# Halving the chunk size of the opening layer-norm, transpose and router pipeline (16 to 8 tiles), with the weight loads and splits moved to later chunk numbers

A Trainium2 kernel in raw Bass, reviewed for correctness before it was run.

## The reference

~~~python
import numpy as np
import jax
import jax.numpy as jnp
def _softmax(x, axis=-1):
    return jax.nn.softmax(x, axis=axis)
def _gelu(x):
    return jax.nn.gelu(x, approximate=True)
def _silu(x):
    return jax.nn.silu(x)
def _sigmoid(x):
    return jax.nn.sigmoid(x)
def _layernorm(x, axis=-1, eps=1e-05):
    m = jnp.mean(x, axis=axis, keepdims=True)
    v = jnp.var(x, axis=axis, keepdims=True)
    return (x - m) / jnp.sqrt(v + eps)
def _scatter_add(tgt, idx, src, axis=0):
    return tgt.at[idx].add(src)
def _segment_sum(src, seg, n):
    return jax.ops.segment_sum(src, seg, n)
kernel_name = 'mk_prb_d1_jaxref_r8_73d949'
def setup_inputs(seed: int=0):
    np.random.seed(seed)
    _w = jnp.asarray
    def _L0_attn_setup():
        import jax, jax.numpy as jnp
        import numpy as np
        from math import sqrt
        ROPE_BASE = 6000.0
        def _rope_tables(seq_len, rope_dim, dtype):
            inv_freq = 1.0 / ROPE_BASE ** (jnp.arange(0, rope_dim, 2, dtype=jnp.float32) / rope_dim)
            t = jnp.arange(seq_len, dtype=jnp.float32)
            freqs = jnp.outer(t, inv_freq)
            emb = jnp.concatenate([freqs, freqs], axis=-1)
            return (jnp.cos(emb).astype(dtype), jnp.sin(emb).astype(dtype))
        def _rotate_half(x):
            x1, x2 = jnp.split(x, 2, axis=-1)
            return jnp.concatenate([-x2, x1], axis=-1)
        key = jax.random.key(seed)
        k1, k2, k3 = jax.random.split(key, 3)
        B, S, D = (2, 256, 128)
        H, DK = (16, 64)
        x = jax.random.normal(k1, (B, S, D), dtype=jnp.float32)
        W_qkv = jax.random.normal(k2, (3, H, DK, D), dtype=jnp.float32) * 0.02
        W_o = jax.random.normal(k3, (D, H * DK), dtype=jnp.float32) * 0.02
        return {'x': x, 'W_qkv': W_qkv, 'W_o': W_o}
    _L0_attn_in = _L0_attn_setup()
    def _L0_ffn_setup():
        import jax, jax.numpy as jnp
        import numpy as np
        TOP_K = 2
        key = jax.random.key(seed)
        ks = jax.random.split(key, 5)
        B, T, D, F, E = (2, 256, 128, 512, 8)
        x = jax.random.normal(ks[0], (B, T, D), dtype=jnp.float32)
        router_w = jax.random.normal(ks[1], (D, E + 1), dtype=jnp.float32) * 0.02
        router_b = jax.random.normal(ks[2], (E + 1,), dtype=jnp.float32) * 0.02
        w1 = jax.random.normal(ks[3], (E, D, F), dtype=jnp.float32) * 0.02
        w2 = jax.random.normal(ks[4], (E, F, D), dtype=jnp.float32) * 0.02
        return {'x': x, 'router_w': router_w, 'router_b': router_b, 'w1': w1, 'w2': w2}
    _L0_ffn_in = _L0_ffn_setup()
    _d = {'L0_attn_x': _L0_attn_in['x'], 'L0_attn_W_qkv': _L0_attn_in['W_qkv'], 'L0_attn_W_o': _L0_attn_in['W_o'], 'L0_ffn_router_w': _L0_ffn_in['router_w'], 'L0_ffn_router_b': _L0_ffn_in['router_b'], 'L0_ffn_w1': _L0_ffn_in['w1'], 'L0_ffn_w2': _L0_ffn_in['w2']}
    _x0 = _d['L0_attn_x']
    _d['L0_attn_x'] = jax.random.normal(jax.random.fold_in(jax.random.key(seed), 1), (32, 256, 128), dtype=_x0.dtype)
    del _x0
    return _d
def reference(L0_attn_x, L0_attn_W_qkv, L0_attn_W_o, L0_ffn_router_w, L0_ffn_router_b, L0_ffn_w1, L0_ffn_w2):
    def _L0_attn_ref(x, W_qkv, W_o):
        import jax, jax.numpy as jnp
        import numpy as np
        from math import sqrt
        ROPE_BASE = 6000.0
        def _rope_tables(seq_len, rope_dim, dtype):
            inv_freq = 1.0 / ROPE_BASE ** (jnp.arange(0, rope_dim, 2, dtype=jnp.float32) / rope_dim)
            t = jnp.arange(seq_len, dtype=jnp.float32)
            freqs = jnp.outer(t, inv_freq)
            emb = jnp.concatenate([freqs, freqs], axis=-1)
            return (jnp.cos(emb).astype(dtype), jnp.sin(emb).astype(dtype))
        def _rotate_half(x):
            x1, x2 = jnp.split(x, 2, axis=-1)
            return jnp.concatenate([-x2, x1], axis=-1)
        B, S, D = x.shape
        _, H, DK, _ = W_qkv.shape
        rope_dim = DK // 2
        qkv = jnp.einsum('bsm,qhdm->bqhsd', x, W_qkv)
        cos, sin = _rope_tables(S, rope_dim, x.dtype)
        qk = qkv[:, :2, :, :, :rope_dim]
        qk_rot = qk * cos + _rotate_half(qk) * sin
        qkv = qkv.at[:, :2, :, :, :rope_dim].set(qk_rot)
        Q, K, V = (qkv[:, 0], qkv[:, 1], qkv[:, 2])
        scores = jnp.einsum('bhqd,bhkd->bhqk', Q, K)
        causal = jnp.triu(jnp.ones((S, S), dtype=bool), k=1)
        scores = jnp.where(causal, -jnp.inf, scores) / sqrt(DK)
        attn = jax.nn.softmax(scores, axis=-1)
        out = jnp.einsum('bhqk,bhkd->bhqd', attn, V)
        out = out.transpose(0, 2, 1, 3).reshape(B, S, H * DK)
        return jnp.einsum('bsh,dh->bsd', out, W_o)
    def _L0_ffn_ref(x, router_w, router_b, w1, w2):
        import jax, jax.numpy as jnp
        import numpy as np
        TOP_K = 2
        E = w1.shape[0]
        logits = x @ router_w + router_b
        probs = jax.nn.softmax(logits, axis=-1)
        top_v, top_i = jax.lax.top_k(probs, TOP_K)
        gates = jnp.sum(jax.nn.one_hot(top_i, E + 1, dtype=x.dtype) * top_v[..., None], axis=-2)
        h = jax.nn.gelu(jnp.einsum('btd,edf->ebtf', x, w1), approximate=False)
        y = jnp.einsum('ebtf,efd->ebtd', h, w2)
        out = jnp.einsum('bte,ebtd->btd', gates[..., :E], y) + gates[..., E:] * x
        return out
    x = L0_attn_x
    xn = _layernorm(x, axis=-1)
    x = x + _L0_attn_ref(xn, L0_attn_W_qkv, L0_attn_W_o) + _L0_ffn_ref(xn, L0_ffn_router_w, L0_ffn_router_b, L0_ffn_w1, L0_ffn_w2)
    return x
_drawn_inputs = setup_inputs
def setup_inputs(seed=0):
    import zlib
    import numpy as np
    out = dict(_drawn_inputs(seed))
    spreads = {}
    factors = {'L0_ffn_router_b': 4.64,
     'L0_ffn_w1': 5.693,
     'L0_ffn_w2': 5.602,
     'L0_attn_W_qkv': 2.808,
     'L0_attn_W_o': 2.831}
    for name, (base, spread) in spreads.items():
        noise = np.random.default_rng([zlib.crc32(name.encode()), seed]).standard_normal(out[name].shape)
        drawn = base * np.exp(spread * noise) if base else spread * noise
        out[name] = jnp.asarray(drawn.astype(out[name].dtype))
    for name, factor in factors.items():
        out[name] = (out[name] * factor).astype(out[name].dtype)
    return out
~~~

## The kernel before

This version passed the check below.

Parts that the change does not touch are left out, as marked.

~~~python
from contextlib import ExitStack
import concourse.bass as bass
from concourse import mybir
F32 = mybir.dt.float32
F16 = mybir.dt.float16
I16 = mybir.dt.int16
I32 = mybir.dt.int32
ALU = mybir.AluOpType
ACT = mybir.ActivationFunctionType
AX = mybir.AxisListType
P = 128
B, SEQ, D = 32, 256, 128
H, DK = 16, 64
ROPE = DK // 2
E, F = 8, 512
NT = B * SEQ // P
TPS = SEQ // P
GRP = 4
NG = H // GRP
FB = F // P
TOP = 2
MID = B // 2
PER = NT // MID
EARLY = 4
ET = 2 * P
MAX_T = NT * P // ET
TILES = TOP * NT * P // ET + E
SPARE = P
ROWS = SPARE + TILES * ET
BODY = 4
BITS = E.bit_length() - 1
BACKS = 4
LC = 16
NL = NT // LC
LQ = LC // 4
W_SCALE = 64.0
UNSCALE = 1.0 / W_SCALE
EPS = 1e-5
MASKED = 3.0e38
PW = P + 2 * P
PROLOGUE = [("rest", 0), ("rest", 1), ("rope", 0), ("rope", 1), ("rest", 2), ("rest", 3), ("rope", 2), ("rope", 3),
            ("v_low", 0), ("v_low", 1)]
PAIRS = H // 2
OPENERS = ((0, "rope", 0), (0, "rest", 0), (1, "rope", 1), (1, "rest", 1), (2, "v_high", 0), (2, "rest", 2),
           (3, "rope", 2), (3, "v_high", 1), (4, "rope", 3), (4, "rest", 3))
USUAL = ((0, "rope", 1), (0, "rest", 2), (1, "rope", 2), (1, "rest", 3), (2, "rope", 3), (2, "v_high", 0),
         (4, "v_high", 1))
AHEAD = ((5, "rest", 0), (6, "rope", 0), (7, "rest", 1))
OUTPUT_OF = {0: (5, 1), 1: (3, 2)}
LAST_OUTPUT = 6
VALUES = ((6, "v_low", 0), (7, "v_low", 1))
PJ_BANKS = 2
ROPES = 4
STACKED = 16
LO_HI = ((1, 0), (0, 1), (0, 0))
MIX_AT = 3
EARLY_AT = ((), (0, 1), (2, 3), (), (), (), (), ())
T_LAG, PV_LAG, OUT_LAG, INV_LAG, SPLIT_LAG, BACK_LAG = 1, 2, 2, 3, 4, 2
DVE_TURNED = (2, 4, 6, 8)
QUAD = 4
OUTPUTS = 3
SUMS = 2 * QUAD
OPENING, FORMER, TURN, REOPEN, LATTER, FINAL = range(6)
FILLS = (OPENING, REOPEN)
def plan(b):
    nearer, further = b + 1 < B, b + 2 < B and b != MID - 1
    opening = b in (0, MID)
    steps = [(p, kind, j, b + 2) for p, kind, j in AHEAD if further]
    steps += [(p, kind, j, b if kind == "v_high" else b + 1)
              for p, kind, j in (OPENERS if opening else USUAL) if nearer or kind == "v_high"]
    for t, (p, back) in OUTPUT_OF.items():
        if b % MID >= back:
            steps.append((p, "y", t, b - back))
    if b in (MID - 1, B - 1):
        steps.append((LAST_OUTPUT, "y", 1, b - 1))
    steps += [(p, kind, j, b + 1) for p, kind, j in VALUES if nearer]
    return sorted(steps, key=lambda step: step[0])
UNITS = [(None, None, kind, j, 0) for kind, j in PROLOGUE]
for _b in range(B):
    UNITS += [(_b, s, kind, j, of) for s, kind, j, of in plan(_b)]
    if _b in (MID - 1, B - 1):
        UNITS += [(_b, PAIRS, "y", t, _b) for t in range(TPS)]
def sends_until(into, tile, n):
    return sum(1 for t in range(tile + 1) for k in range(TOP) if (t, k) < (tile, n) and sent_into(t, k) == into)
def sent_into(tile, n):
    return n if tile >= PER else 0
def attention_and_experts(nc, x, wqk, wvo, rw, rb, experts, tables, sorted_x, sorted_y, out):
    with ExitStack() as ctx:
        def sb(name, shape, dt):
            return ctx.enter_context(nc.sbuf_tensor(name, shape, dt))
        def sem(name):
            return ctx.enter_context(nc.semaphore(name))
        acc = sb("acc", [P, NT, D], F32)
        xnT_hi = sb("xnT_hi", [P, NT * P], F16)
        xnT_lo = sb("xnT_lo", [P, NT * P], F16)
        wqk_hi = sb("wqk_hi", [P, 16, P], F16)
        wqk_lo = sb("wqk_lo", [P, 16, P], F16)
        wvo_hi = sb("wvo_hi", [P, 2, H * DK], F16)
        wvo_lo = sb("wvo_lo", [P, 2, H * DK], F16)
        wv_hi, wv_lo = wvo_hi[:, 0, :], wvo_lo[:, 0, :]
        wo_hi, wo_lo = (w[:, 1, :].rearrange("p (j d) -> p j d", j=8) for w in (wvo_hi, wvo_lo))
        rw_f = sb("rw_f", [P, E + 1], F32)
        rw_hi = sb("rw_hi", [P, E + 1], F16)
        rw_lo = sb("rw_lo", [P, E + 1], F16)
        rb_all = sb("rb_all", [P, E + 1], F32)
        gates = sb("gates", [P, NT, TOP], F32)
        slots = sb("slots", [P, NT, TOP], I32)
# ... lines 108 to 176 left out
        bank = [ctx.enter_context(nc.psum_tensor(f"bank{i}", [P, 512], F32)) for i in range(8)]
        PJ, SC, TP = bank[0:2], bank[2:4], bank[4:6]
        PV = [b[:, 0:SEQ] for b in bank[6:8]]
        INV = [b[:, SEQ:2 * SEQ] for b in bank[6:8]]
        LG = bank[6:8]
        XB, HB, YB = bank[0:2], bank[2:6], bank[6:8]
# ... lines 183 to 188 left out
        mean_done, squared, var_done, rstd_done, xn_done = (sem(n) for n in ("mean_done", "squared", "var_done", "rstd_done", "xn_done"))
        xT_ready, xT_hi, xT_done, logits_ready, exp_logits = (sem(n) for n in ("xT_ready", "xT_hi", "xT_done", "logits_ready", "exp_logits"))
        logits_done, mixed = sem("logits_done"), sem("mixed")
        cleared, held_ready, behind_ready, routed, owned = (sem(n) for n in ("cleared", "held_ready", "behind_ready", "routed", "owned"))
        send_ready, cleared_second, rows_joined = sem("send_ready"), sem("cleared_second"), sem("rows_joined")
        sent = [sem("sent_first"), sem("sent_second")]
        pj_ready = sem("pj_ready")
        rest_hi, rest_lo = sem("rest_hi"), sem("rest_lo")
        turn_done, rope_sum, rope_hi = (sem(n) for n in ("turn_done", "rope_sum", "rope_hi"))
        q_rope_lo, k_rope_lo = sem("q_rope_lo"), sem("k_rope_lo")
        v_ready = sem("v_ready")
        q_stacked = [sem(f"q_stacked{r}") for r in range(GRP)]
        k_stacked = [sem(f"k_stacked{r}") for r in range(GRP)]
        s_ready, s_masked, exp_done, inv_done, t_ready, pv_done = (sem(n) for n in (
            "s_ready", "s_masked", "exp_done", "inv_done", "t_ready", "pv_done"))
        inv_hi, inv_ready, inv_turned = (sem(n) for n in ("inv_hi", "inv_ready", "inv_turned"))
        t_out = [sem("t_out_dve"), sem("t_out_act")]
        o_out, o_scaled, o_hi, o_done = sem("o_out"), sem("o_scaled"), sem("o_hi"), sem("o_done")
        y_done = sem("y_done")
        xs_in = [sem(f"xs_in{i}") for i in range(BODY)]
        xs_ready, xs_high, xs_done = (sem(n) for n in ("xs_ready", "xs_high", "xs_done"))
        h_ready, h_gelu, h_hi, h_hi_act, h_lo, y2_ready, y2_done = (sem(n) for n in (
            "h_ready", "h_gelu", "h_hi", "h_hi_act", "h_lo", "y2_ready", "y2_done"))
        ys_out = [sem(f"ys_out{i}") for i in range(2)]
        gathered = [sem(f"gathered{i}") for i in range(BACKS)]
        combined, stored = sem("combined"), sem("stored")
        block = ctx.enter_context(nc.Block())
        MADE = 6
        ZEROED = 3 + E + 1 + 3
        sorted_x2 = nc.dram_tensor("sorted_x2_dram", (ROWS, D), F32, kind="Internal").ap()
        x_tiles = x.rearrange("b (t p) d -> p (b t) d", p=P)
        out_tiles = out.rearrange("b (t p) d -> p (b t) d", p=P)
        def head_rows(unit, c):
            g = 8 * (unit // 2) + 4 * (c // 2) + 2 * (unit % 2)
            dims = slice(c % 2 * 16, c % 2 * 16 + 16)
            return raw_qk[:, g:g + 2, :].rearrange("p g (r n) -> p r g n", r=GRP)[:, :, :, dims]
        WQK = [(4 * unit + c, head_rows(unit, c)) for unit in range(4) for c in range(4)]
        def by_head(w):
            return w.rearrange("p (r g n) -> p r g n", r=GRP, g=2)
        def evicted(b, s):
            before = sum(1 for turned in DVE_TURNED if turned <= s)
            return (t_out[0], 4 * b + before) if s in DVE_TURNED else (t_out[1], 12 * b + s + 1 - before)
        def past(b, p, lag):
            return (b, p - lag) if p >= lag else None if b in (0, MID) else (b - 1, p - lag + PAIRS)
        def former_samples(body):
            body(0, 0, OPENING)
            for b in range(1, MID - 1):
                body(b, b % 2, FORMER)
            body(MID - 1, 1, TURN)
        def latter_samples(body):
            body(MID, 0, REOPEN)
            for b in range(MID + 1, B - 1):
                body(b, b % 2, LATTER)
            body(B - 1, 1, FINAL)
        def units_at(b, p):
            return [(kind, j, of, u, PJ[u % PJ_BANKS]) for u, (at, period, kind, j, of) in enumerate(UNITS) if (at, period) == (b, p)]
        def due(b, p, lag):
            then = past(b, p, lag)
            return units_at(*then) if then else []
        def parts(kind, j):
            of, first_c = q_part if j < 2 else k_part, 0 if kind == "rope" else 2
            return [of[:, first_c:first_c + 2, l, j % 2, :] for l in range(2)]
        def both(psum):
            return psum[:].rearrange("p (c t) -> p c t", c=2)
        def read_out(kind, j, of):
            return {"rest": (rest_lo, 4 * of + j + 1), "rope": (turn_done, ROPES * of + j + 1), "v_low": (v_ready, 4 * of + j + 1),
                    "v_high": (v_ready, 4 * of + j + 3), "y": (y_done, 2 * of + j + 1)}[kind]
        def bank_free(u):
            _, _, kind, j, of = UNITS[u - PJ_BANKS]
            return read_out(kind, j, of)
        @block.sync
        def _(sp):
            for i in range(NL):
                sp.dma_start(acc[:, i * LC:(i + 1) * LC, :], x_tiles[:, i * LC:(i + 1) * LC, :]).then_inc(x_in[i], 16)
                if i == 1:
                    sp.dma_start(raw_qk.rearrange("p g n -> p (g n)"), wqk[:, 0:16 * P]).then_inc(wqk_in, 16)
            sp.dma_start(raw_vo, wvo).then_inc(wvo_in, 16)
            def clear(rows, done):
                pair = rows.rearrange("(k p) d -> p k d", p=P)
                for i in range(4):
                    n = ROWS // P // 4
                    at, k = i * n, n if i < 3 else ROWS // P - 3 * n
                    sp.dma_start(pair[:, at:at + k, :], zero_rows.unsqueeze(1).broadcast_to([P, k, D])).then_inc(done, 16)
            sp.wait_ge(zeroed, ZEROED)
            clear(sorted_x, cleared)
            sp.dma_start(sorted_y[0:SPARE, :], zero_rows).then_inc(cleared, 16)
            clear(sorted_x2, cleared_second)
            def load_expert(e):
                sp.dma_start(raw_e[e], experts[:, e * 2 * F:(e + 1) * 2 * F]).then_inc(raw_in[e], 16)
            def stack(of, to, done, r):
                sp.dma_start(to[:, r, :, :, :].rearrange("p l u n -> p (l u n)"),
                             of[32 * r:32 * r + 32, :, :, :, :].rearrange("p c l u n -> p c (l u n)")).then_inc(done[r], 16)
            def stack_q(n, parity):
                sp.wait_ge(rest_lo, 4 * n + 2)
                sp.wait_ge(q_rope_lo, 2 * n + 2)
                for r in range(GRP):
                    stack(q_part, q_stack[parity], q_stacked, r)
            def stack_k(n, parity):
                sp.wait_ge(rest_lo, 4 * n + 4)
                sp.wait_ge(k_rope_lo, 2 * n + 2)
                for r in range(GRP):
                    stack(k_part, k_stack[parity], k_stacked, r)
            stack_q(0, 0)
            stack_k(0, 0)
            sp.wait_ge(split, 3)
            for e in range(EARLY):
                load_expert(e)
            def sample(b, parity, at):
                if at == OPENING:
                    sp.wait_ge(owned, 1)
                if at != FINAL:
                    stack_q(b + 1, 1 - parity)
                    stack_k(b + 1, 1 - parity)
                if at == TURN:
                    for r in range(GRP):
                        sp.wait_ge(q_stacked[r], STACKED * (b + 2))
                        sp.wait_ge(k_stacked[r], STACKED * (b + 2))
                    for e in range(EARLY, E):
                        load_expert(e)
                if at in (REOPEN, LATTER, FINAL):
                    store_former(b)
                if b >= MID + 2:
                    store_own(b - 2)
            def store_former(b):
                u = b - MID
                sp.wait_ge(combined, TOP * PER * u + TOP * TPS)
                tiles_at = slice(TPS * u, TPS * u + TPS) if isinstance(u, int) else bass.ds(TPS * u, TPS)
                sp.dma_start(out_tiles[:, tiles_at, :], acc[:, tiles_at, :]).then_inc(stored, 16)
            def store_own(b):
                sp.wait_ge(y_done, TPS * b + TPS)
                tiles_at = slice(TPS * b, TPS * b + TPS) if isinstance(b, int) else bass.ds(TPS * b, TPS)
                sp.dma_start(out_tiles[:, tiles_at, :], acc[:, tiles_at, :]).then_inc(stored, 16)
            former_samples(sample)
            def load(i, k):
                at = SPARE + i * ET
                for rows, to in ((sorted_x, xs), (sorted_x2, xs_second)):
                    tile = rows[at:at + ET, :] if isinstance(i, int) else rows[bass.ds(at, ET), :]
                    sp.dma_start(to[k], tile.rearrange("(k p) d -> p k d", p=P)).then_inc(xs_in[k], 16)
            for n in range(TOP):
                sp.wait_ge(sent[n], 16 * sends_until(n, NT, 0))
            sp.wait_ge(exp_done, H * MID)
            sp.wait_ge(y_done, TPS * (MID - 1))
            for i in range(BODY):
                load(i, i)
            def body(n, last):
                for k in range(BODY):
                    i = BODY * n + k
                    if not last:
                        sp.wait_ge(xs_ready, i + 1)
# ... lines 338 to 350 left out
        def _(pool):
# ... lines 352 to 377 left out
            for i in range(NL):
                ts = slice(i * LC, (i + 1) * LC)
                pool.wait_ge(var_done, i + 1)
                nc.gpsimd.tensor_tensor(rstd[:, ts], variance[:, ts], half[:, ts], ALU.pow).then_inc(rstd_done, 1)
# ... lines 382 to 431 left out
                    pool.wait_ge(routed, 1)
                for t in range(TPS):
                    at = b * TPS + t
                    a, scale, add = acc[:, at, :], mix_scale[:, at:at + 1], mix_add[:, at:at + 1]
                    last = nc.gpsimd.tensor_scalar(a, a, scale, add, ALU.mult, ALU.add)
                last.then_inc(mixed, 1)
            def join_rows(i, k):
                pool.wait_ge(xs_in[k], 32 * (i // BODY) + 32)
                nc.gpsimd.tensor_tensor(xs[k], xs[k], xs_second[k], ALU.add).then_inc(rows_joined, 1)
            def gather(b, k):
                u = b - MID
                tile, n = (TPS * u if k < 4 else TPS * b) + k % 4 // TOP, k % TOP
                if not (u == 0 and k < BACKS):
                    pool.wait_ge(combined, TOP * PER * u + k - BACKS + 1)
                nc.gpsimd.indirect_dma_start(
                    out=stage[:, k % BACKS, :], out_offset=None, in_=sorted_y[0:ROWS, :],
                    in_offset=bass.IndirectOffsetOnAxis(ap=slots[:, tile, n:n + 1], axis=0)).then_inc(gathered[k % BACKS], 16)
            pool.wait_ge(routed, 1)
            pool.wait_ge(cleared, 16 * 5)
            def sample(b, parity, at):
                for p in range(PAIRS):
                    then = past(b, p, SPLIT_LAG)
                    if then:
                        o_split(8 * then[0] + then[1], then[1], then[0] % 2)
                    for kind, j, of, u, psum in due(b, p, 2):
                        if kind == "rope" and j < 2:
                            q_rope_low(j, of)
                    if b < MID:
                        if p % TOP == 0:
                            normalise_row(b, p // TOP)
                        send(b, p)
                    else:
                        gather(b, p)
                    for kind, j, of, u, psum in units_at(b, p):
                        if kind == "rope":
                            rope_add(j, of)
                    if p == MIX_AT:
                        if b >= MID:
                            mix(b)
                        elif b > 0:
                            mix(b - 1)
            def rest_of(b):
                if b == MID - 1:
                    mix(b)
                for p in range(PAIRS - SPLIT_LAG, PAIRS):
                    o_split(8 * b + p, p, b % 2)
            former_samples(sample)
            rest_of(MID - 1)
            for i in range(TILES):
                join_rows(i, i % BODY)
            for done in ys_out:
                pool.wait_ge(done, 16 * TILES // 2)
            latter_samples(sample)
            rest_of(B - 1)
        @block.scalar
        def _(act):
            def raw(dst, src):
                nc.scalar.activation(dst, src, ACT.Copy, scale=W_SCALE).then_inc(raw_hi, 1)
            def square(i):
                act.wait_ge(mean_done, i + 1)
                for t in range(LC):
                    at = i * LC + t
                    last = nc.scalar.activation(xn[i % 2][:, t, :], acc[:, at, :], ACT.Square, bias=neg_mean[:, at:at + 1],
                                                accum_out=squares[:, at:at + 1])
                last.then_inc(squared, 1)
            def xT_high(i):
                for q in range(LQ):
                    n = i * LQ + q
                    act.wait_ge(xT_ready, n + 1)
                    nc.scalar.activation(xnT_hi[:, n * 512:(n + 1) * 512], bank[n % 4][:], ACT.Copy).then_inc(xT_hi, 1)
            for i in range(NL):
                square(i)
                if i >= 1:
                    xT_high(i - 1)
                if i == 1:
                    act.wait_ge(const_in, 96)
                    raw(rw_hi[:], rw_f[:])
                    act.wait_ge(wqk_in, 16)
                    for at, of in WQK:
                        last = nc.scalar.activation(by_head(wqk_hi[:, at, :]), of, ACT.Copy, scale=W_SCALE)
                    last.then_inc(raw_hi, 1)
                if i == 2:
                    act.wait_ge(wvo_in, 16)
                    raw(wvo_hi[:].rearrange("p k n -> p (k n)"), raw_vo)
            xT_high(NL - 1)
            def rest_high(j, u, psum, m, staged_before):
                if staged_before:
                    if j % 2 == 0:
                        for done in (q_stacked if j < 2 else k_stacked):
                            act.wait_ge(done, STACKED * m)
                act.wait_ge(pj_ready, u + 1)
                nc.scalar.activation(parts("rest", j)[0], both(psum), ACT.Copy,
                                     scale=-UNSCALE / 8 if j < 2 else UNSCALE).then_inc(rest_hi, 1)
            def rope_high(j, m):
                act.wait_ge(rope_sum, ROPES * m + j + 1)
                nc.scalar.activation(parts("rope", j)[0], roped[j % 2], ACT.Copy).then_inc(rope_hi, 1)
            def v_copy(kind, t, u, psum, done):
                if done is not None:
                    act.wait_ge(pv_done, done)
                act.wait_ge(pj_ready, u + 1)
                at = 0 if kind == "v_low" else 512
                nc.scalar.activation(v_sb[:, t, at:at + 512], psum[:], ACT.Copy, scale=UNSCALE).then_inc(v_ready, 1)
            for n, (kind, j) in enumerate(PROLOGUE):
                if kind == "rest":
                    rest_high(j, n, PJ[n % PJ_BANKS], 0, False)
                elif kind == "rope":
                    rope_high(j, 0)
                else:
                    v_copy(kind, j, n, PJ[n % PJ_BANKS], None)
                if n == 1:
                    act.wait_ge(logits_done, 1)
                    nc.scalar.activation(prob, logit, ACT.Exp).then_inc(exp_logits, 1)
            def split_high(e):
                act.wait_ge(raw_in[e], 16)
                nc.scalar.activation(w_hi[:, e, :, :], raw_e[e].rearrange("p (k f) -> p k f", k=2),
                                     ACT.Copy, scale=W_SCALE).then_inc(raw_hi, 1)
            for e in range(EARLY):
                split_high(e)
            def t_evict(G, s):
                act.wait_ge(t_ready, G + 1)
                if not (isinstance(G, int) and G < 4):
                    act.wait_ge(pv_done, G - 3)
                nc.scalar.activation(probsT[:, s % 4, :], TP[s % 2][:, 0:PW], ACT.Copy).then_inc(t_out[1], 1)
            def o_copy(J, j):
                act.wait_ge(inv_turned, J + 1)
                if J >= OUTPUTS:
                    act.wait_ge(o_done, J - OUTPUTS + 1)
                nc.scalar.activation(o_whole[:, J % OUTPUTS, :], PV[j % 2], ACT.Copy).then_inc(o_out, 1)
            def exps(b, s, at_first):
                G = 16 * b + s
                act.wait_ge(s_masked, G + 1)
                if not (at_first and s < 4):
                    act.wait_ge(t_ready, G - 3)
                if not (at_first and s < SUMS) and s % QUAD == 0:
                    act.wait_ge(inv_done, G // QUAD - 1)
                for t, (at, w) in enumerate(((0, P), (P, 2 * P))):
                    last = nc.scalar.activation(probs[:, s % 4, at:at + w], masked[:, s % 4, at:at + w], ACT.Exp,
                                                bias=neg_max[:, s % 4, t:t + 1], scale=-1.0,
                                                accum_out=total[:, s % SUMS, t:t + 1])
                last.then_inc(exp_done, 1)
            def sample(b, parity, at):
                for p in range(PAIRS):
                    turned(past(b, p, OUT_LAG))
                    then = past(b, p, INV_LAG)
                    if then:
                        o_copy(8 * then[0] + then[1], then[1])
                    for s in (2 * p, 2 * p + 1):
                        exps(b, s, at == OPENING)
                    for kind, j, of, u, psum in units_at(b, p):
                        if kind == "rest":
                            rest_high(j, u, psum, of, True)
                        elif kind in ("v_low", "v_high"):
                            v_copy(kind, j, u, psum, 16 * of - 8 if kind == "v_low" else None if at == OPENING else 16 * of)
                    for kind, j, of, u, psum in due(b, p, 1):
                        if kind == "rope":
                            rope_high(j, of)
# ... lines 588 to 606 left out
            def xs_part(i, k):
                act.wait_ge(xs_ready, i + 1)
                if not (isinstance(i, int) and i < 2):
                    act.wait_ge(h_ready, 2 * i - 2)
                nc.scalar.activation(xs_hi[k % 2], XB[k % 2][:, 0:ET], ACT.Copy).then_inc(xs_high, 1)
            def output(i, k, first):
                act.wait_ge(y2_ready, i + 1)
                if not first:
                    act.wait_ge(ys_out[k % 2], 16 * (i // 2) if isinstance(i, int) else 8 * (i - k % 2))
                nc.scalar.activation(ys[k % 2].rearrange("p k d -> p (k d)"), YB[k % 2][:, 0:ET], ACT.Copy).then_inc(y2_done, 1)
            def body(n, first, last):
                for k in range(BODY):
                    i = BODY * n + k
                    if not (last and k == BODY - 1):
                        xs_part(i + 1, k + 1)
                    for j in range(2):
                        act.wait_ge(h_ready, 2 * i + j + 1)
                        if not (first and k < 2):
                            act.wait_ge(h_lo, 2 * i + j - 3)
                        nc.scalar.activation(hid[k % 2 * 2 + j], HB[k % 2 * 2 + j][:], ACT.Gelu, scale=UNSCALE).then_inc(h_gelu, 1)
                    act.wait_ge(h_gelu, 2 * i + 2)
                    if not (first and k < 2):
                        act.wait_ge(y2_ready, i - 1)
                    nc.scalar.activation(hid_hi[k % 2][:, 2:4, :].rearrange("p f t -> p (f t)"), hid[k % 2 * 2 + 1],
                                         ACT.Copy).then_inc(h_hi_act, 1)
                    if not (first and k == 0):
                        output(i - 1, (k - 1) % BODY, first and k <= 2)
            xs_part(0, 0)
            body(0, True, False)
            with act.Fori(1, TILES // BODY - 1) as n:
                body(n, False, False)
            body(TILES // BODY - 1, False, True)
            nc.scalar.activation(warm[:], rstd[:, 0:1], ACT.Exp, scale=0.0)
            output(TILES - 1, BODY - 1, False)
            latter_samples(sample)
            rest_of(B - 1, FINAL)
        @block.vector
        def _(dve):
            steps = [0]
            def step(ins):
                steps[0] += 1
                ins.then_inc(dv, 1)
                dve.wait_ge(dv, steps[0])
            def low(dst, src, hi, n):
                dve.wait_ge(raw_hi, n)
                return nc.vector.scalar_tensor_tensor(dst, src, W_SCALE, hi, ALU.mult, ALU.subtract)
            def xT_low(i):
                for q in range(LQ):
                    n = i * LQ + q
                    dve.wait_ge(xT_hi, n + 1)
                    nc.vector.tensor_tensor(xnT_lo[:, n * 512:(n + 1) * 512], bank[n % 4][:],
                                            xnT_hi[:, n * 512:(n + 1) * 512], ALU.subtract).then_inc(xT_done, 1)
            def means(i):
                ts = slice(i * LC, (i + 1) * LC)
                dve.wait_ge(x_in[i], 16)
                step(nc.vector.reduce_sum(mix_add[:, ts], acc[:, ts, :], axis=AX.X))
                nc.vector.tensor_scalar(neg_mean[:, ts], mix_add[:, ts], -1.0 / D, None, ALU.mult).then_inc(mean_done, 1)
            def normalise(i):
                ts = slice(i * LC, (i + 1) * LC)
                dve.wait_ge(squared, i + 1)
                nc.vector.tensor_scalar(variance[:, ts], squares[:, ts], 1.0 / D, EPS, ALU.mult, ALU.add).then_inc(var_done, 1)
                if i >= 1:
                    xT_low(i - 1)
                dve.wait_ge(rstd_done, i + 1)
                for t in range(LC):
                    at = i * LC + t
                    last = nc.vector.tensor_scalar(xn[i % 2][:, t, :], acc[:, at, :], neg_mean[:, at:at + 1], rstd[:, at:at + 1],
                                                   ALU.add, ALU.mult)
                last.then_inc(xn_done, 1)
            means(0)
            for i in range(NL):
                if i + 1 < NL:
                    means(i + 1)
                normalise(i)
                if i == 1:
                    low(rw_lo[:], rw_f[:], rw_hi[:], 1).then_inc(split, 1)
                    for at, of in WQK:
                        hi, lo = by_head(wqk_hi[:, at, :]), by_head(wqk_lo[:, at, :])
                        for h in range(2):
                            last = low(lo[:, :, h, :], of[:, :, h, :], hi[:, :, h, :], 2)
                    last.then_inc(split, 1)
            low(wvo_lo[:].rearrange("p k n -> p (k n)"), raw_vo, wvo_hi[:].rearrange("p k n -> p (k n)"), 3).then_inc(split, 1)
            xT_low(NL - 1)
            best, key = variance, mix_add[:]
            def per_expert(v):
                return v.unsqueeze(2).broadcast_to([P, NT, E + 1])
            def router_logits():
                dve.wait_ge(logits_ready, 1)
                bias = rb_all[:].unsqueeze(1).broadcast_to([P, NT // 2, E + 1])
                for i in range(2):
                    last = nc.vector.scalar_tensor_tensor(
                        logit[:, i * NT // 2:(i + 1) * NT // 2, :],
                        LG[i][:, 0:NT // 2 * (E + 1)].rearrange("p (t e) -> p t e", e=E + 1),
                        UNSCALE, bias, ALU.mult, ALU.add)
                step(last)
                step(nc.vector.reduce_max(best, logit, axis=AX.X))
                nc.vector.tensor_tensor(logit, logit, per_expert(best), ALU.subtract).then_inc(logits_done, 1)
            def router_shares():
                dve.wait_ge(exp_logits, 1)
                step(nc.vector.reduce_sum(best, prob, axis=AX.X))
                step(nc.vector.reciprocal(key, best))
                step(nc.vector.tensor_tensor(prob, prob, per_expert(key), ALU.mult))
            def router_best(n, pick):
                ranks = rank[:].unsqueeze(1).broadcast_to([P, NT, E + 1])
                step(nc.vector.reduce_max(best, prob, axis=AX.X))
                step(nc.vector.tensor_tensor(pick, prob, per_expert(best), ALU.is_ge))
                step(nc.vector.tensor_tensor(pick, pick, ranks, ALU.mult))
            def router_choice(n, pick):
                step(nc.vector.reduce_max(key, pick, axis=AX.X))
                step(nc.vector.tensor_tensor(pick, pick, per_expert(key), ALU.is_equal))
                passed = skip if n == 0 else key
                step(nc.vector.scalar_tensor_tensor(passed, pick[:, :, E], UNSCALE, best, ALU.mult, ALU.mult))
                nc.vector.scalar_tensor_tensor(gates[:, :, n], best, UNSCALE, passed, ALU.mult, ALU.subtract)
                if n == 0:
                    step(nc.vector.scalar_tensor_tensor(prob, pick, -4.0, prob, ALU.mult, ALU.add))
                else:
                    step(nc.vector.tensor_tensor(skip, skip, key, ALU.add))
            def router_slots():
                chosen = [pick[:, :, 0:E].rearrange("p t e -> p e t") for pick in (pick0, pick1)]
                step(nc.vector.tensor_tensor(running, chosen[0], chosen[1], ALU.add))
                flat = running.rearrange("p e t -> p (e t)")
                step(nc.vector.tensor_tensor_scan(reached, flat, flat, 0.0, ALU.add, ALU.max))
                nc.vector.memset(held[:, 0:1], 0.0)
                counted = reached.rearrange("p (e t) -> p e t", e=E)
                nc.vector.tensor_copy(held[:, 1:], counted[:, :, NT - 1]).then_inc(held_ready, 1)
                nc.vector.memset(summed[:, :, 0:1], 0.0)
                nc.vector.memset(first_tile[:, 0:1], 0.0)
                dve.wait_ge(made, MADE)
                nc.vector.tensor_copy(lane, lane_i[:])
                step(nc.vector.tensor_copy(grid, grid_i))
                step(nc.vector.tensor_scalar(bounds, grid[:, 0:MAX_T], float(ET), None, ALU.mult))
                dve.wait_ge(behind_ready, 1)
                step(nc.vector.tensor_copy(summed[:, :, 1:], bank[6][:, 0:2 * E].rearrange("p (k e) -> p k e", k=2)))
                step(nc.vector.tensor_tensor(apart, summed[:, :, 1:], summed[:, :, 0:E], ALU.subtract))
                behind, count = apart[:, 0, :], apart[:, 1, :]
                step(nc.vector.tensor_tensor(fills, count.unsqueeze(2).broadcast_to([P, E, MAX_T]),
                                             bounds.unsqueeze(1).broadcast_to([P, E, MAX_T]), ALU.is_gt))
                step(nc.vector.reduce_sum(tiles, fills, axis=AX.X))
                step(nc.vector.tensor_tensor(base, behind, held[:, 0:E], ALU.subtract))
                step(nc.vector.tensor_tensor_scan(first_tile[:, 1:], tiles, tiles, 0.0, ALU.add, ALU.max))
                step(nc.vector.scalar_tensor_tensor(base, first_tile[:, 0:E], float(ET), base, ALU.mult, ALU.add))
                step(nc.vector.scalar_tensor_tensor(counted, counted, float(SPARE - 1), base.unsqueeze(2).broadcast_to([P, E, NT]),
                                                    ALU.add, ALU.add))
                slot = counted.rearrange("p e t -> p t e")
                for n, pick in enumerate((pick0, pick1)):
                    step(nc.vector.tensor_tensor(by_slot, pick[:, :, 0:E], slot, ALU.mult))
                    step(nc.vector.reduce_sum(best, by_slot, axis=AX.X))
                    step(nc.vector.scalar_tensor_tensor(best, pick[:, :, E], lane, best, ALU.mult, ALU.add))
                    step(nc.vector.tensor_copy(slots[:, :, n], best))
# ... lines 756 to 950 left out
        def _(pe):
# ... lines 952 to 957 left out
            def logits(i):
                pe.wait_ge(xT_done, (i + 1) * LQ)
                pe.wait_ge(split, 1)
                for t in range(i * LC, (i + 1) * LC):
                    at = t % (NT // 2) * (E + 1)
                    ts = slice(t * P, (t + 1) * P)
# ... lines 964 to 1129 left out
def rotation_tables(np):
# ... lines 1131 to 1135 left out
    one = np.tile(one, (GRP, 1))
    return np.stack([one * np.float32(-UNSCALE / 8), one * np.float32(UNSCALE)]).astype(np.float32)
def kernel(**inputs):
# ... lines 1139 to 1164 left out
    args = [nc.dram_tensor(f"{n}_dram", a.shape, F32, kind="ExternalInput").ap() for n, a in arrays.items()]
    out = nc.dram_tensor("out_dram", (B, SEQ, D), F32, kind="ExternalOutput").ap()
    sorted_x, sorted_y = (nc.dram_tensor(n, (ROWS, D), F32, kind="Internal").ap() for n in ("sorted_x_dram", "sorted_y_dram"))
# ... lines 1168 to 1171 left out
~~~

## The change

The opening phase streams `x` in chunks through mean, square, normalise, transpose, fp16 hi/lo split and router logits, with each engine working on a different chunk. Halving `LC` to 8 gives eight smaller chunks, so the first DMA lands sooner and the engines overlap at a finer grain. The `wqk` load and the weight splits move from chunk 1 to chunk 3, and the `wvo` split from chunk 2 to chunk 5. They therefore stay at about the same point in the stream of tiles and do not stall ScalarE on a load still in flight.

~~~diff
--- before.py
+++ after.py
@@ -29,9 +29,9 @@
 ROWS = SPARE + TILES * ET
 BODY = 4
 BITS = E.bit_length() - 1
 BACKS = 4
-LC = 16
+LC = 8
 NL = NT // LC
 LQ = LC // 4
 W_SCALE = 64.0
 UNSCALE = 1.0 / W_SCALE
@@ -259,9 +259,9 @@
         @block.sync
         def _(sp):
             for i in range(NL):
                 sp.dma_start(acc[:, i * LC:(i + 1) * LC, :], x_tiles[:, i * LC:(i + 1) * LC, :]).then_inc(x_in[i], 16)
-                if i == 1:
+                if i == 3:
                     sp.dma_start(raw_qk.rearrange("p g n -> p (g n)"), wqk[:, 0:16 * P]).then_inc(wqk_in, 16)
             sp.dma_start(raw_vo, wvo).then_inc(wvo_in, 16)
             def clear(rows, done):
                 pair = rows.rearrange("(k p) d -> p k d", p=P)
@@ -502,16 +502,16 @@
             for i in range(NL):
                 square(i)
                 if i >= 1:
                     xT_high(i - 1)
-                if i == 1:
+                if i == 3:
                     act.wait_ge(const_in, 96)
                     raw(rw_hi[:], rw_f[:])
                     act.wait_ge(wqk_in, 16)
                     for at, of in WQK:
                         last = nc.scalar.activation(by_head(wqk_hi[:, at, :]), of, ACT.Copy, scale=W_SCALE)
                     last.then_inc(raw_hi, 1)
-                if i == 2:
+                if i == 5:
                     act.wait_ge(wvo_in, 16)
                     raw(wvo_hi[:].rearrange("p k n -> p (k n)"), raw_vo)
             xT_high(NL - 1)
             def rest_high(j, u, psum, m, staged_before):
@@ -677,9 +677,9 @@
             for i in range(NL):
                 if i + 1 < NL:
                     means(i + 1)
                 normalise(i)
-                if i == 1:
+                if i == 3:
                     low(rw_lo[:], rw_f[:], rw_hi[:], 1).then_inc(split, 1)
                     for at, of in WQK:
                         hi, lo = by_head(wqk_hi[:, at, :]), by_head(wqk_lo[:, at, :])
                         for h in range(2):
~~~

## The check

The check is the build for the chip, then a run in the instruction-level simulator with its race detector on. The run must end, and the outputs must be finite and agree with the reference within bounds. The ways it can end:

A. it passes
B. a data race: two accesses to the same memory (SBUF, PSUM or DRAM) that nothing orders, a PSUM bank conflict among them
C. a semaphore race: a wait that different increments can meet, or an increment or clear that is not ordered with a wait and can change what the wait sees
D. deadlock or hang: instructions wait on each other for ever, whether the build finds the cycle, the simulator stops, or the run times out
E. NaN or inf turns up in an output or on the way
F. wrong values: finite, but they differ from the reference by more than the check allows
G. a read of memory that was never written or still holds another tile's data, or an access out of bounds
H. the build refuses the kernel: no space, an operand or instruction that the hardware rules do not allow, or a check of the builder such as low-precision accumulation
I. the chip stops the program with an error

## The review, before the run

Numbers: NT = 64, so LC = 8, NL = 8 and LQ = 2. `xT_ready`, `xT_hi` and `xT_done` still total 16. `mean_done`, `squared`, `var_done`, `rstd_done` and `xn_done` now total 8, and every visible wait is written in i, n or NL.

**Order of the splits (least trust).** `split` first rises on VectorE after `normalise(3)`; before, it rose after `normalise(1)`. TensorE's `logits(i)` holds `pe.wait_ge(split, 1)`, and its call site is left out and unchanged. The helper takes a chunk number and waits `xT_done` at `(i + 1) * LQ`, so it looks built to alternate with the transposes. The natural order is transposes of i, then `logits(i - 1)`.

Traced with that order:
- TensorE transposes chunks 0 and 1, enters `logits(0)` and waits for `split >= 1`.
- VectorE runs `normalise(2)`. Its `xT_low(1)` needs `xT_hi` 4, which chunk 1 supplies.
- VectorE enters `normalise(3)`. Its `xT_low(2)` waits for `xT_hi` 5, which needs `xT_ready` 5, the transposes of chunk 2.
- Those transposes stand behind `logits(0)` in TensorE's stream.
- ScalarE at i = 3 is stuck in `xT_high(2)`, ahead of `raw(rw_hi[:], rw_f[:])`, so `raw_hi` stays 0 as well.

That is a closed cycle. Calling `logits(i)` straight after its own transposes closes it too.

The old version escaped. There `split` came after `normalise(1)`, whose `xT_low(0)` needs only the transposes of chunk 0. The new version is safe only if TensorE transposes at least chunks 0 to 2 before its first logits, for instance with all logits after all transposes.

**`xn[i % 2]`.** `square(i)` overwrites the buffer of chunk i-2. ScalarE has already run `xT_high(i-2)`, which waits for every `xT_ready` of that chunk. VectorE writes after `squared`. Safe.

**`bank[n % 4]`.** A chunk now uses two banks, so a bank returns after two chunks. `xT_low(i-2)` precedes the `xn_done` of chunk i in VectorE order, and it follows ScalarE's read through `xT_hi`. If the transposes wait on `xn_done`, as the design suggests, reuse is ordered. ScalarE and VectorE read one bank in turn because of `dve.wait_ge(xT_hi, n + 1)`. The logits use banks 6 and 7, so they do not meet banks 0 to 3.

**`raw_hi`.** ScalarE still increments in the order rw, wqk, wvo. VectorE waits for 1, 2 and 3 in that order. Safe.

**Loads.** Each x chunk has its own `x_in[i]`. `wqk` is now issued after chunk 3, the same byte position as before. `raw_vo` is read at i = 5 after `wvo_in`. Expert loads still wait for `split` 3. Safe.

**GpSimd.** Its loop runs NL times on `var_done` and `rstd_done`, and the counts match.

**Space and shapes.** Chunk buffers stay equal or shrink. Four more semaphores, if `x_in` is sized by NL, leave the count below the 256 on the core, of which some are reserved. The slices `i * LC` cover 64 tiles exactly, and `n * 512` covers 8192 columns. A hidden buffer carved from an LC-sized area could overflow, but nothing shown suggests one.

**Numerics.** The operations on each tile are the same, so values should not move.

The danger is a wait cycle across TensorE, VectorE and ScalarE in the opening loop, and it turns on unseen TensorE order. The chunked form of `logits` favours alternation.

Chances: A 0.36, B 0.03, C 0.01, D 0.54, E 0.01, F 0.02, G 0.01, H 0.02, I 0.00.

Forecast: D.

## The result

The version deadlocked.

~~~text
DeadlockException: Deadlock detected!
simulate(): machine quiescent with 72 timeline(s) still parked — deadlock:
  core 0 I-15158: parked on DeviceAcquire { device: Engine { engine: PE, component: WAIT_STAGE }, role: OTHER, parts: DeviceParts { mask: 65535, mode: 0 } }
  core 0 I-15158: parked on SemWait { wait: SyncWait { sync_type: semaphore, id: 120, ant_name: Some("split"), wait_mode: sem_ge_imm, wait_value: Some(1), wait_reg: None }, receive_overhead_ns: 29 }
  core 0 I-15159: parked on DeviceAcquire { device: Engine { engine: PE, component: WAIT_STAGE }, role: OTHER, parts: DeviceParts { mask: 65535, mode: 0 } }
  core 0 I-15160: parked on DeviceAcquire { device: Engine { engine: PE, component: WAIT_STAGE }, role: OTHER, parts: DeviceParts { mask: 65535, mode: 0 } }
  core 0 I-15161: parked on DeviceAcquire { device: Engine { engine: PE, component: WAIT_STAGE }, role: OTHER, parts: DeviceParts { mask: 65535, mode: 0 } }
  core 0 I-15162: parked on DeviceAcquire { device: Engine { engine: PE, component: WAIT_STAGE }, role: OTHER, parts: DeviceParts { mask: 65535, mode: 0 } }
  core 0 I-15163: parked on DeviceAcquire { device: Engine { engine: PE, component: WAIT_STAGE }, role: OTHER, parts: DeviceParts { mask: 65535, mode: 0 } }
  core 0 I-15164: parked on DeviceAcquire { device: Engine { engine: PE, component: WAIT_STAGE }, role: OTHER, parts: DeviceParts { mask: 65535, mode: 0 } }
  core 0 I-15165: parked on DeviceAcquire { device: Engine { engine: PE, component: WAIT_STAGE }, role: OTHER, parts: DeviceParts { mask: 65535, mode: 0 } }
  core 0 I-15175: p
~~~

## The repair

A later version passed the same check. Against the failing version:

~~~diff
--- before.py
+++ after.py
@@ -497,21 +497,22 @@
             def xT_high(i):
                 for q in range(LQ):
                     n = i * LQ + q
                     act.wait_ge(xT_ready, n + 1)
                     nc.scalar.activation(xnT_hi[:, n * 512:(n + 1) * 512], bank[n % 4][:], ACT.Copy).then_inc(xT_hi, 1)
             for i in range(NL):
                 square(i)
                 if i >= 1:
                     xT_high(i - 1)
-                if i == 3:
+                if i == 1:
                     act.wait_ge(const_in, 96)
                     raw(rw_hi[:], rw_f[:])
+                if i == 3:
                     act.wait_ge(wqk_in, 16)
                     for at, of in WQK:
                         last = nc.scalar.activation(by_head(wqk_hi[:, at, :]), of, ACT.Copy, scale=W_SCALE)
                     last.then_inc(raw_hi, 1)
                 if i == 5:
                     act.wait_ge(wvo_in, 16)
                     raw(wvo_hi[:].rearrange("p k n -> p (k n)"), raw_vo)
             xT_high(NL - 1)
             def rest_high(j, u, psum, m, staged_before):
@@ -672,20 +673,21 @@
                     at = i * LC + t
                     last = nc.vector.tensor_scalar(xn[i % 2][:, t, :], acc[:, at, :], neg_mean[:, at:at + 1], rstd[:, at:at + 1],
                                                    ALU.add, ALU.mult)
                 last.then_inc(xn_done, 1)
             means(0)
             for i in range(NL):
                 if i + 1 < NL:
                     means(i + 1)
                 normalise(i)
+                if i == 1:
+                    low(rw_lo[:], rw_f[:], rw_hi[:], 1).then_inc(split, 1)
                 if i == 3:
-                    low(rw_lo[:], rw_f[:], rw_hi[:], 1).then_inc(split, 1)
                     for at, of in WQK:
                         hi, lo = by_head(wqk_hi[:, at, :]), by_head(wqk_lo[:, at, :])
                         for h in range(2):
                             last = low(lo[:, :, h, :], of[:, :, h, :], hi[:, :, h, :], 2)
                     last.then_inc(split, 1)
             low(wvo_lo[:].rearrange("p k n -> p (k n)"), raw_vo, wvo_hi[:].rearrange("p k n -> p (k n)"), 3).then_inc(split, 1)
             xT_low(NL - 1)
             best, key = variance, mix_add[:]
             def per_expert(v):
~~~

## Which parts matter

Each of these was run through the same check:

- only the part of the repair at lines 506 to 509 (from `if i == 3:`) of the failing version: deadlocked, as before
- only the part of the repair at lines 681 to 682 (from `if i == 3:`) of the failing version: deadlocked, as before

## Why

**The fault.** The change puts the router-weight split too late. VectorE runs `low(rw_lo[:], rw_f[:], rw_hi[:], 1).then_inc(split, 1)` under `if i == 3:`. ScalarE runs `raw(rw_hi[:], rw_f[:])`, which feeds it, also under `if i == 3:`. TensorE holds `pe.wait_ge(split, 1)` in `logits(i)`.

**What comes before the split, in code order.** With `LC = 8`, LQ is 2.
- VectorE at i = 3 calls `normalise(3)` before the split, and that calls `xT_low(2)`. That waits for `xT_hi` 5, then 6.
- ScalarE at i = 3 first calls `square(3)` and `xT_high(2)`. The latter waits for `xT_ready` 5 and raises `xT_hi` to 5, then does the same with 6.
- `xT_ready` 5 and 6 belong to the transposes of chunk 2 on TensorE.

So `split` cannot reach 1 until TensorE has transposed chunk 2. TensorE is parked with `ant_name: Some("split")` and `wait_value: Some(1)`, so it has met a wait on `split` before any increment. If chunk 2's transposes stand behind that wait in TensorE's stream, the cycle closes: TensorE waits for VectorE, VectorE for ScalarE's `xT_hi`, and ScalarE for TensorE's `xT_ready`.

**Why the old version passed.** At i = 1, the steps on transposed data ahead of the split were those of chunk 0, `xT_low(0)` on VectorE and `xT_high(0)` on ScalarE, so only chunk 0 had to be transposed. Moving from chunk 1 of 16 tiles to chunk 3 of 8 keeps the same position counted in tiles, since both end at tile 32. It makes the split depend on the transposes of chunk 2 instead of chunk 0.

**The repair.** It moves two things back to i = 1 and leaves the wqk work at i = 3:
- ScalarE's `act.wait_ge(const_in, 96)` and `raw(rw_hi[:], rw_f[:])`;
- VectorE's `low(rw_lo[:], ...)` with its increment of `split`.

Of the transposes, the split again depends on those of chunk 0 only. The order of `raw_hi` (rw, wqk, wvo) and of `split` is unchanged. This removes the dependency that made the cycle, so it is a cure.

**Both halves are needed, as the partial runs show.**
- With only ScalarE's half, VectorE still has `xT_low(2)` ahead of the split, and the cycle through chunk 2 remains.
- With only VectorE's half, `low` at i = 1 waits for `raw_hi` 1. ScalarE raises that at i = 3, after `square(3)`, which waits for `mean_done` 4. VectorE would supply it from `means(3)` at its own i = 2, behind the waiting `low`. ScalarE and VectorE then block each other whatever TensorE does.

**What has nothing to do with it.** `LC = 8`, the wqk load after chunk 3, the wqk split at i = 3 and the wvo split at i = 5 all stay in the version that passed.

**What is not settled.** The body of TensorE's opening loop is left out, and the tool text is cut off before any entry that names ScalarE or VectorE. The passing repair and the park on `split` fit the first logits standing before chunk 2's transposes, but do not show whether chunk 1's transposes come before it. If they do, VectorE stops in `xT_low(2)` and ScalarE in `xT_high(2)`. If they do not, the two stop one chunk earlier, in `xT_low(1)` and `xT_high(1)`.

## On a chip

It would hang on a chip as well: the cycle is made of the kernel's own semaphore waits, and the Trainium skill's "Debugging Trainium Hangs" lists an unsatisfiable set of semaphore waits as a cause of hangs. TensorE's reordering would not break the cycle, because "TensorE: Matmul & The Clock Gate" limits it to pulling weight loads ahead, while matmuls, transposes among them, stay in program order. No chip run is shown.

## The review in hindsight

The review was right in both letter and cause. The deciding step was to list what precedes the increment of `split` in VectorE's stream: "Its `xT_low(2)` waits for `xT_hi` 5, which needs `xT_ready` 5, the transposes of chunk 2." It then placed ScalarE's `xT_high(2)` ahead of `raw(rw_hi[:], rw_f[:])` and contrasted this with the old version, which needed the transposes of chunk 0 only.

It also stated a condition without which the change could not be safe, namely three chunks transposed before the first logits. It marked that TensorE's order was unseen, which accounts for the 0.36 left on passing. The review has no real flaw. The park on `split` with value 1 is the wait it named.

## What to carry to other kernels

When the chunk size of a hand-synchronised pipeline changes, one-off work tied to a chunk number must be checked by pipeline distance in chunks, not by its position in the data. For each increment that another engine waits on, list every wait ahead of it in its own stream and ask whether the waiting engine must first get past that point to satisfy one of them, directly or through a third engine. If one engine's one-off step feeds another's, check the two streams together when either step moves: here either half of the repair alone still deadlocked.
